# Mamba block and block-quantised gated feed-forward, each followed by a norm

A Trainium2 kernel in raw Bass, and a series of changes to it. Each change is traced through the code, then its result is given.

The kernel works through two sequences in chunks of 512 rows, alternating sides, and each chunk passes through 16 state steps. In a step the tensor engine replicates the B and C rows, the scalar engine copies the C row into `c_row`, the vector engine runs the scan, and gpsimd, or for two states of the last chunk the vector engine, weighs the result into a four-slot `prod` ring that the tensor engine sums into `y_bank`. Two pairs of products per chunk are added on gpsimd first, so that the tensor engine reads them as one. Work on neighbouring chunks, such as the next convolution, the earlier output projection, norms and feed-forward, is placed at fixed steps of the same loop. Counting semaphores, most with targets computed from the chunk and state indices, order the engines and the DMAs.

## The inputs

The reference program's inputs, by name, type and shape:

~~~text
L0_attn_x: float32 [2, 2048, 128]
L0_attn_W_in: float32 [128, 512]
L0_attn_conv_w: float32 [256, 1, 4]
L0_attn_conv_b: float32 [256]
L0_attn_W_x: float32 [256, 33]
L0_attn_A_log: float32 [256, 16]
L0_attn_D_param: float32 [256]
L0_attn_dt_bias: float32 [256]
L0_attn_W_out: float32 [256, 128]
L0_ffn_w_gate: float32 [352, 128]
L0_ffn_w_up: float32 [352, 128]
L0_ffn_w_down: float32 [128, 352]
~~~

## The kernel

This version passes the check below. Parts that the changes do not touch are left out, as marked.

~~~python
from contextlib import ExitStack
import concourse.bass as bass
from concourse import mybir
F32 = mybir.dt.float32
BF16 = mybir.dt.bfloat16
I32 = mybir.dt.int32
ALU = mybir.AluOpType
ACT = mybir.ActivationFunctionType
AX_X = mybir.AxisListType.X
P = 128
T = 512
TT = T // P
DM = 128
NH = 2
DI = NH * P
NS = 16
NTAP = 4
HALO = NTAP - 1
FI = 352
FJ = -(-FI // P)
FP = FJ * P
QB = 16
XBLK = TT * DM // QB
HBLK = TT * FI // QB
WCOLS = 2 * FP + FI
EPS = 1e-5
EXPONENT = 0x7F800000
HALF_BIT = 0x00400000
MAGIC = float(2 ** 22)
SHRINK = 1.0 + 2.0 ** -22
N_DECAY, N_DRIVE, N_H, N_CROW, N_PROD = 4, 4, 4, 4, 4
VEC_STATES = (13, 15)
PAIRED = (2, 8)
LOOK = 2
LAG = 2
WARM_UP = 18
WARM_UP_MORE = 5
HID_STEPS = (1, 2, 3, 4, 5, 6, 7, 10)
HID_PLACES = ((3, 0), (3, 1), (3, 2), (4, 0), (4, 1), (4, 2), (5, 0), (8, 0))
X1_PLACES = ((10, 2), (10, 2), (10, 2), (10, 2), (11, 0), (11, 1), (11, 2), (12, 2))
WEIGHT_PLACES = ((5, 0), (5, 1), (5, 2), (6, 0), (6, 2), (7, 0), (7, 2), (8, 0), (8, 2), (9, 2))
NORM1_PLACES = ((6, 1), (6, 2), (7, 0))
NORM2_PLACES = ((12, 2), (12, 2), (12, 2))
KEEP_LAG = 3
class Chunk:
    def __init__(self, block, side):
        self.block, self.side = block, side
        self.i = block * 2 + side
    def next(self):
        return Chunk(self.block, 1) if self.side == 0 else Chunk(self.block + 1, 0)
    def prev(self):
        return Chunk(self.block - 1, 1) if self.side == 0 else Chunk(self.block, 0)
def is_chunk(c, i):
    return isinstance(c.i, int) and c.i == i
def due(count):
    return not isinstance(count, int) or count > 0
def mamba_ffn_program(nc, x, W_in, conv_w, conv_b, W_x, A_log, D_param, dt_bias, W_out,
                      w_gate, w_up, w_down, eye, selector, out):
    n_seq, seq_len, _ = x.shape
    n_chunks = n_seq * seq_len // T
    assert n_seq == 2 and seq_len % T == 0 and n_chunks % 2 == 0
    ctx = ExitStack()
    with ctx:
        def sb(name, shape, dt=F32):
            return ctx.enter_context(nc.sbuf_tensor(name, shape, dt))
        def bank(name):
            return ctx.enter_context(nc.psum_tensor(name, [P, T], F32))
        def sem(name):
            return ctx.enter_context(nc.semaphore(name))
        ident = sb("ident", [P, P])
        sel = sb("sel", [3 * 2 * NS, 2 * NS, P], BF16)
        w_in = sb("w_in", [P, 2 * DI])
        taps_bc = sb("taps_bc", [P, DI, NTAP])
        w_conv = sb("w_conv", [P, NTAP, DI])
        conv_bias = sb("conv_bias", [P, NH])
        w_x = sb("w_x", [P, NH, 2 * NS + 1])
        w_dt = sb("w_dt", [P, NH, P])
        a_neg = sb("a_neg", [P, NH, NS])
        d_skip = sb("d_skip", [P, NH])
        dt_b = sb("dt_b", [P, NH])
        w_out = sb("w_out", [P, NH, DM])
        gate_t = sb("gate_t", [P, FP])
        up_t = sb("up_t", [P, FP])
        down_t = sb("down_t", [P, FJ, DM])
        zeros = sb("zeros", [P, T], BF16)
        minus_half = sb("minus_half", [P, TT])
        eps = sb("eps", [P, TT])
        minus_one = sb("minus_one", [P, TT])
        x_rows = sb("x_rows", [P, 2, TT, DM])
        x_t = sb("x_t", [P, 2, HALO + T])
        xc = sb("xc", [P, 2, NH, T])
        silu_z = sb("silu_z", [P, 2, NH, T])
        bc_rest = sb("bc_rest", [2 * NS, T])
        bc_mid = sb("bc_mid", [2 * NS, T], BF16)
        bc_parts = sb("bc_parts", [3 * 2 * NS, 2, T], BF16)
        dt_in = sb("dt_in", [P, NH, T])
        dt_e = sb("dt_e", [P, NH, T])
# ... lines 98 to 133 left out
        loaded = sem("loaded")
        loaded_ffn = sem("loaded_ffn")
        zeros_ready = sem("zeros_ready")
        ws_pool = sem("ws_pool")
# ... lines 138 to 181 left out
        rstd1 = sem("rstd1")
        shift1 = sem("shift1")
        x1_ready = sem("x1_ready")
        qx = sem("qx")
        qx_turned = sem("qx_turned")
        qxt_ready = sem("qxt_ready")
        gate_done = sem("gate_done")
        up_done = sem("up_done")
        gate_ready = sem("gate_ready")
        hid_ready = sem("hid_ready")
        qh = sem("qh")
        qh_turned = sem("qh_turned")
        qht_ready = sem("qht_ready")
        down_done = sem("down_done")
        res2 = sem("res2")
        bn2 = sem("bn2")
        mv2 = sem("mv2")
        var2 = sem("var2")
        mean2 = sem("mean2")
        rstd2 = sem("rstd2")
        shift2 = sem("shift2")
        rows_ready = sem("rows_ready")
        stored = sem("stored")
        def steps(c, s):
            return c.i * NS + (s + 1)
        def by_vector(c, s):
            return is_chunk(c, n_chunks - 1) and s in VEC_STATES
        def pool_prods(c, s):
            return c.i * NS + sum(not by_vector(c, t) for t in range(s + 1))
        def vec_prods(c, s):
            return sum(by_vector(c, t) for t in range(s + 1))
        def pairs(c, s):
            return c.i * len(PAIRED) + sum(t <= s for t in PAIRED)
        def back(c, s, n):
            s -= n
            while s < 0:
                c, s = c.prev(), s + NS
            if isinstance(c.i, int) and c.i < 0:
                return None
            return c, s
        def ahead(c, s, n):
            s += n
            while s >= NS:
                c, s = c.next(), s - NS
            return c, s
        up_bank = (w_bank[1], w_bank[2], w_bank[0], w_bank[1])
        gate_bank = (w_bank[0], w_bank[1], w_bank[2], w_bank[0])
        turn_qh_bank = (w_bank[2],) * FJ
        conv_bank = z_bank = (w_bank[0], w_bank[1])
        bc_bank, r_bank, turn_x_bank, turn_qx_bank = w_bank[0], w_bank[1], w_bank[2], w_bank[2]
        out_bank, down_bank = w_bank[2], w_bank[0]
        last_turn_qh_bank = (b_bank[0], b_bank[1], c_bank)
        last_down_bank = y_bank[1]
        def run(eng, body, tail):
            half = n_chunks // 2
            body(Chunk(-1, 1), True, False, False, False)
            body(Chunk(0, 0), True, True, False, False)
            body(Chunk(0, 1), True, True, True, False)
            body(Chunk(1, 0), True, True, True, True)
            with eng.Fori(1, half - 1, 1) as j:
                body(Chunk(j, 1), True, True, True, True)
                body(Chunk(j + 1, 0), True, True, True, True)
            body(Chunk(half - 1, 1), False, True, True, True)
            tail(Chunk(half - 1, 1), Chunk(half - 1, 0))
        n_loads, n_loads_ffn = 8, 7
        block = ctx.enter_context(nc.Block())
        @block.sync
        def _(sp):
            def load(dst, src, slow=False, to=loaded):
                sp.dma_start(dst, src, allow_slow_non_contiguous=slow).then_inc(to, 16)
            def load_rows(k):
                if due(k.i - 1):
                    sp.wait_ge(x_turned, k.i - 1)
                sp.dma_start(x_rows[:, k.side], rows_of(x, k)).then_inc(x_in[k.side], 16)
            def store(k):
                sp.wait_ge(rows_ready, k.i + 1)
                sp.dma_start(rows_of(out, k), out_rows[:, :, :]).then_inc(stored, 16)
            def rows_of(t, k):
                return t[k.side, bass.ds(k.block * T, T), :].rearrange("(t p) d -> p t d", p=P)
            load_rows(Chunk(0, 0))
            load(ident[:, :], eye)
            load(taps_bc[:, :, :], conv_w.rearrange("d o k -> o d k").broadcast_to([P, DI, NTAP]))
            load(w_in[:, :], W_in)
            load(conv_bias[:, :], conv_b.rearrange("(h p) -> p h", p=P), slow=True)
            load(w_x[:, :, :], W_x.rearrange("(h p) n -> p h n", p=P))
            load(dt_b[:, :], dt_bias.rearrange("(h p) -> p h", p=P), slow=True)
            load(a_neg[:, :, :], A_log.rearrange("(h p) n -> p h n", p=P))
            load(sel[:, :, :], selector)
            load_rows(Chunk(0, 1))
            load(d_skip[:, :], D_param.rearrange("(h p) -> p h", p=P), slow=True, to=loaded_ffn)
            load(w_out[:, :, :], W_out.rearrange("(h p) n -> p h n", p=P), to=loaded_ffn)
            load(w_raw[:, 2 * FP:WCOLS], w_down, to=loaded_ffn)
            sp.wait_ge(ws_pool, 5)
            full = FI // P * P
            for n, w in enumerate((w_gate, w_up)):
                load(w_raw[:, n * FP:n * FP + full].rearrange("p (j d) -> p j d", d=DM),
                     w[0:full, :].rearrange("(j p) d -> p j d", p=P), to=loaded_ffn)
                load(w_raw[0:FI - full, n * FP + full:(n + 1) * FP], w[full:FI, :], to=loaded_ffn)
            def body(c, A, B, C, D):
                n, m, q = c.next(), c.prev(), c.prev().prev()
                if A and due(n.i - 1):
                    load_rows(n)
                if C:
                    if due(m.i):
                        sp.wait_ge(res1, m.i)
                    sp.dma_start(x_res[:, :, :], rows_of(x, m)).then_inc(xr_in, 16)
                if D and not is_chunk(q, 0):
                    store(q.prev())
            def tail(m, q):
                sp.wait_ge(res1, m.i)
                sp.dma_start(x_res[:, :, :], rows_of(x, m)).then_inc(xr_in, 16)
                store(q.prev())
                store(q)
                store(m)
            run(sp, body, tail)
            sp.wait_ge(stored, 16 * (n_chunks + 1))
        @block.tensor
        def _(pe):
            mm, turn = nc.tensor.matmul, nc.tensor.transpose
            def warm_up(n_products):
                for _ in range(n_products):
                    mm(w_bank[0][:, :], zeros[:, 0:P], zeros[:, :], start=True, stop=True)
            pe.wait_ge(zeros_ready, 1)
            warm_up(WARM_UP)
            pe.wait_ge(loaded, 16 * n_loads)
            def turn_weights():
                pe.wait_ge(ws_vec, SETUP_Q)
                pe.wait_ge(xt_ready, 2)
                pe.wait_ge(v_ready, 2)
                pe.wait_ge(bc_r1, 2)
                for n in range(3):
                    for j in range(FJ):
                        last = turn(w_bank[n][:, j * P:(j + 1) * P],
                                    w_quant[:, (n * FJ + j) * P:(n * FJ + j + 1) * P], ident[:, :])
                    last.then_inc(ws_pe, 1)
            def turn_x(k):
                if due(k.i):
                    pe.wait_ge(xt_ready, k.i)
                if due(k.i - 2):
                    pe.wait_ge(hid_ready, (k.i - 3) * TT + 2)
                pe.wait_ge(x_in[k.side], (k.block + 1) * 16)
                for t in range(TT):
                    last = turn(turn_x_bank[:, t * P:(t + 1) * P], x_rows[:, k.side, t], ident[:, :])
                last.then_inc(x_turned, 1)
            def conv(k, half, first):
                if first == 0 and due(k.i):
                    if half == 0:
                        pe.wait_ge(bc_r1, k.i)
                    else:
                        pe.wait_ge(v_ready, k.i)
                if first == 0 and due(k.i - 2):
                    pe.wait_ge(hid_ready, (k.i - 3) * TT + 3 + half)
                pe.wait_ge(xt_ready, k.i + 1)
                if is_chunk(k, 0) and half == 0 and first == 0:
# ... lines 336 to 341 left out
            def z(k, half):
                pe.wait_ge(xc_ready, k.i * NH + half + 1)
                mm(z_bank[half][:, :], w_in[:, DI + half * P:DI + (half + 1) * P], x_t[:, k.side, HALO:HALO + T],
                   start=True, stop=True).then_inc(z_done, 1)
            def bc(k):
                pe.wait_ge(xc_ready, (k.i + 1) * NH)
# ... lines 348 to 360 left out
            def rows(c, s):
                if s == 0:
                    pe.wait_ge(bc_ready, c.i + 1)
                if p := back(c, s, 2):
                    pe.wait_ge(drive_ready, steps(*p))
                mm(b_bank[s % 2][:, :], sel[:, s], bc_parts[:, c.side], start=True, stop=True).then_inc(b_rep, 1)
                if p := back(c, s, 1):
                    pe.wait_ge(c_ready, steps(*p))
                mm(c_bank[:, :], sel[:, NS + s], bc_parts[:, c.side], start=True, stop=True).then_inc(c_rep, 1)
            def add(c, s):
                if s + 1 in PAIRED:
                    return
                if s == 0 and due(c.i):
                    pe.wait_ge(y_out, c.i)
                if s in PAIRED:
                    pe.wait_ge(paired, pairs(c, s))
                elif by_vector(c, s):
                    pe.wait_ge(vec_prod, vec_prods(c, s))
                else:
                    pe.wait_ge(pool_prod, pool_prods(c, s))
                for half in range(NH):
                    last = mm(y_bank[half][:, :], ident[:, :], prod[:, ring_of["prod"](c, s), half],
                              start=s == 0, stop=s == NS - 1)
                last.then_inc(summed, 2 if s in PAIRED else 1)
            def add_skip(c):
                pe.wait_ge(skip_ready, c.i + 1)
                for half in range(NH):
                    mm(y_bank[half][:, :], ident[:, :], y_gated[:, half], start=False, stop=False)
# ... lines 389 to 399 left out
            def turn_qx(m, B):
                if B and due(m.i):
                    pe.wait_ge(qht_ready, m.i * FJ)
                pe.wait_ge(qx, (m.i + 1) * QSTEPS)
                for t in range(TT):
                    last = turn(turn_qx_bank[:, t * P:(t + 1) * P], x1_q[:, t], ident[:, :])
                last.then_inc(qx_turned, 1)
            def gate_proj(m, t):
                mm(gate_bank[t][:, 0:FI], x1_qt[:, t * P:(t + 1) * P], gate_t[:, 0:FI],
                   start=True, stop=True).then_inc(gate_done, 1)
            def up_proj(m, t):
                mm(up_bank[t][:, 0:FI], x1_qt[:, t * P:(t + 1) * P], up_t[:, 0:FI],
                   start=True, stop=True).then_inc(up_done, 1)
            def gate_0_1_2(m, A, B):
                if not B:
                    pe.wait_ge(hid_ready, m.i * TT)
                elif due(m.i):
                    pe.wait_ge(res2, m.i)
                else:
                    pe.wait_ge(bc_r1, m.i + 3)
                if A:
                    pe.wait_ge(v_ready, m.i + 3)
                elif B:
                    pe.wait_ge(hid_ready, m.i * TT)
                pe.wait_ge(qxt_ready, m.i + 1)
                gate_proj(m, 0)
                gate_proj(m, 1)
                gate_proj(m, 2)
# ... lines 428 to 434 left out
            def up_2_3(q):
                pe.wait_ge(gate_ready, q.i * TT + 4)
                up_proj(q, 2)
                pe.wait_ge(hid_ready, q.i * TT + 1)
                up_proj(q, 3)
            def turn_qh(q, j, B):
                if B:
                    if j == 0:
                        pe.wait_ge(res1, q.i + 2)
                    else:
                        pe.wait_ge(qht_ready, q.i * FJ + j)
                elif j == 0:
                    pe.wait_ge(drive_ready, n_chunks * NS)
                    pe.wait_ge(c_ready, n_chunks * NS)
                    pe.wait_ge(qht_ready, q.i * FJ)
                pe.wait_ge(qh, (q.i + 1) * QSTEPS)
                bank = (turn_qh_bank if B else last_turn_qh_bank)[j]
                for t in range(TT):
                    last = turn(bank[:, t * P:(t + 1) * P], hid_q[:, t, j * P:(j + 1) * P], ident[:, :])
                last.then_inc(qh_turned, 1)
            def down(q, A, B):
                if A:
                    pe.wait_ge(bc_r1, q.i + 4)
                if not B:
                    pe.wait_ge(y_out, n_chunks)
                    pe.wait_ge(res2, q.i)
                pe.wait_ge(qht_ready, (q.i + 1) * FJ)
                bank = down_bank if B else last_down_bank
                for t in range(TT):
                    for j in range(FJ):
                        last = mm(bank[:, t * P:(t + 1) * P], hid_qt[:, j, t * P:(t + 1) * P], down_t[:, j],
                                  start=j == 0, stop=j == FJ - 1)
                last.then_inc(down_done, 1)
            def body(c, A, B, C, D):
                n, m, q = c.next(), c.prev(), c.prev().prev()
                for s in range(NS):
                    if B:
                        if s == 0 and is_chunk(c, 0):
                            for first in range(LOOK):
                                rows(c, first)
                        if s + LOOK < NS or A:
                            rows(*ahead(c, s, LOOK))
                    if D and s == 0: gate_3_up_0_1(q)
                    if D and s == 1: up_2_3(q)
                    if s == 0 and is_chunk(c, 1): turn_weights()
                    if s == 1 and is_chunk(c, 1):
                        pe.wait_ge(ws_act, 2 + 3)
                    if A and s == 2: turn_x(n)
                    if A and not B and s == 2: warm_up(WARM_UP_MORE)
                    if A and s == 3: conv(n, 0, 0)
                    if A and s == 4: conv(n, 0, 2)
                    if C and s == 5: out_proj(m, A)
                    if A and s == 6: conv(n, 1, 0)
                    if A and s == 7: conv(n, 1, 2)
                    if A and s == 8:
                        z(n, 0)
                        z(n, 1)
                    if A and s == 9: bc(n)
                    if A and s == 10: r(n)
                    if D and s == 8: turn_qh(q, 0, B)
                    if D and s == 9: turn_qh(q, 1, B)
                    if D and s == 10: turn_qh(q, 2, B)
                    if D and s == 11: down(q, A, B)
                    if C and s == 13: turn_qx(m, B)
                    if C and s == 15: gate_0_1_2(m, A, B)
                    if B and s == 14: add_skip(c)
                    p = back(c, s, LAG)
                    if p and B:
                        add(*p)
            def tail(m, q):
                for s in range(NS - LAG, NS):
                    add(m, s)
                gate_3_up_0_1(q)
                up_2_3(q)
                out_proj(m, False)
                turn_qx(m, False)
                gate_0_1_2(m, False, False)
                gate_3_up_0_1(m)
                up_2_3(m)
                for k in (q, m):
                    for j in range(FJ):
                        turn_qh(k, j, False)
                    down(k, False, False)
            run(pe, body, tail)
        @block.scalar
        def _(act):
            fn = nc.scalar.activation
            act.wait_ge(loaded, 16 * n_loads)
            fn(a_neg[:, :, :], a_neg[:, :, :], ACT.Exp).then_inc(ws_act, 1)
            act.wait_ge(ws_act, 1)
            nc.scalar.mul(a_neg[:, :, :], a_neg[:, :, :], -1.0).then_inc(ws_act, 1)
            act.wait_ge(ws_act, 2)
            act.wait_ge(ws_vec, 3)
            def keep_weights():
                act.wait_ge(ws_pe, 3)
                nc.scalar.copy(gate_t[:, :], w_bank[0][:, 0:FP]).then_inc(ws_act, 1)
                nc.scalar.copy(up_t[:, :], w_bank[1][:, 0:FP]).then_inc(ws_act, 1)
                nc.scalar.copy(down_t[:, :, :],
                               w_bank[2][:, 0:FP].rearrange("p (j d) -> p j d", d=DM)).then_inc(ws_act, 1)
            def keep_x(k):
                if due((k.i - 1) * NH):
                    act.wait_ge(conv_done, (k.i - 1) * NH)
                if due((k.i - 1) * NH):
                    act.wait_ge(z_done, (k.i - 1) * NH)
                if due(k.i - 1):
                    act.wait_ge(xt_ready, k.i - 1)
                nc.scalar.copy(x_t[:, k.side, 0:HALO], x_t[:, k.side, T:T + HALO]).then_inc(halo_moved, 1)
                act.wait_ge(halo_moved, k.i + 1)
                act.wait_ge(x_turned, k.i + 1)
                nc.scalar.copy(x_t[:, k.side, HALO:HALO + T], turn_x_bank[:, :]).then_inc(xt_ready, 1)
            def silu_x(k, half):
                act.wait_ge(conv_done, k.i * NH + half + 1)
                if due(k.i - 1):
                    act.wait_ge(skip_ready, k.i - 1)
                    act.wait_ge(u_ready, k.i - 1)
                fn(xc[:, k.side, half], conv_bank[half][:, :], ACT.Silu,
                   bias=conv_bias[:, half:half + 1]).then_inc(xc_ready, 1)
            def silu_of_z(k, half):
                act.wait_ge(z_done, k.i * NH + half + 1)
                if due(k.i - 1):
                    act.wait_ge(y_ready, k.i - 1)
                fn(silu_z[:, k.side, half], z_bank[half][:, :], ACT.Silu).then_inc(z_ready, 1)
            def first_part(k):
                act.wait_ge(bc_done, k.i + 1)
                if not (isinstance(k.i, int) and k.i < 2):
                    if due((k.i - 1) * NS):
                        act.wait_ge(c_rep, (k.i - 1) * NS)
                    if due((k.i - 1) * NS):
                        act.wait_ge(b_rep, (k.i - 1) * NS)
                nc.scalar.copy(bc_parts[0:2 * NS, k.side], bc_bank[0:2 * NS, :]).then_inc(bc_hi, 1)
# ... lines 565 to 571 left out
            def second_part(k):
                act.wait_ge(bc_r1, k.i + 1)
                if due(k.i):
                    act.wait_ge(bc_ready, k.i)
                nc.scalar.copy(bc_mid[:, :], bc_rest[:, :]).then_inc(bc_mi, 1)
                nc.scalar.copy(bc_parts[2 * NS:4 * NS, k.side], bc_rest[:, :]).then_inc(bc_mi, 1)
# ... lines 578 to 592 left out
                last.then_inc(decay_ready, 1)
                act.wait_ge(c_rep, steps(c, s))
                if p := back(c, s, N_CROW):
                    if by_vector(*p):
                        act.wait_ge(vec_prod, vec_prods(*p))
                    else:
                        act.wait_ge(pool_prod, pool_prods(*p))
                nc.scalar.copy(c_row[:, ring_of["c_row"](c, s)], c_bank[:, :]).then_inc(c_ready, 1)
            def keep_state(c, s):
                act.wait_ge(h_ready, steps(c, s))
                nc.scalar.copy(state[:, c.side, :, s], h[:, ring_of["h"](c, s), :, T - 1]).then_inc(state_kept, 1)
            def skip(c):
                if due(c.i):
                    act.wait_ge(o_done, c.i)
                for half in range(NH):
                    last = fn(y_gated[:, half], xc[:, c.side, half], ACT.Identity, scale=d_skip[:, half:half + 1])
                last.then_inc(skip_ready, 1)
            def y_from_psum(m):
                act.wait_ge(summed, (m.i + 1) * NS)
                for half in range(NH):
                    last = nc.scalar.copy(y_gated[:, half], y_bank[half][:, :])
                last.then_inc(y_out, 1)
            def silu_gate(m, t):
                act.wait_ge(gate_done, m.i * TT + t + 1)
                if due(m.i * TT):
                    act.wait_ge(hid_ready, m.i * TT)
                fn(gate[:, t], gate_bank[t][:, 0:FI], ACT.Silu).then_inc(gate_ready, 1)
            def keep_qx(m):
                act.wait_ge(qx_turned, m.i + 1)
                if due(m.i * TT):
                    act.wait_ge(up_done, m.i * TT)
                nc.scalar.copy(x1_qt[:, :], turn_qx_bank[:, :]).then_inc(qxt_ready, 1)
            def norm(k, which, rows, dst, shift_sem, free, free_count, done):
                act.wait_ge(shift_sem, k.i + 1)
                if due(free_count):
                    act.wait_ge(free, free_count)
                for t in range(TT):
                    last = fn(dst[:, t], rows[:, t], ACT.Identity, scale=rstd[:, which, t:t + 1],
                              bias=shift[:, which, t:t + 1])
                last.then_inc(done, 1)
            def norm1(k):
                norm(k, 0, s1_rows, x1[:, k.side], shift1, res2, k.i - 1, x1_ready)
            def norm2(k):
                norm(k, 1, s2_rows, out_rows, shift2, stored, (k.i + 1) * 16, rows_ready)
            def keep_qh(q, j, B):
                act.wait_ge(qh_turned, q.i * FJ + j + 1)
                if due(q.i):
                    act.wait_ge(down_done, q.i)
                nc.scalar.copy(hid_qt[:, j], (turn_qh_bank if B else last_turn_qh_bank)[j][:, :]).then_inc(qht_ready, 1)
            def exp_tables():
                nc.scalar.preload_act_table_set("natural_log_exp_and_others")
            exp_tables()
            def body(c, A, B, C, D):
                n, m, q = c.next(), c.prev(), c.prev().prev()
                for s in range(NS):
                    if B:
                        step(c, s)
                        if p := back(c, s, KEEP_LAG):
                            keep_state(*p)
                    if D and s == 1:
                        for t in range(TT):
                            silu_gate(q, t)
                        exp_tables()
                    if D and not is_chunk(q, 0) and s == 2: norm2(q.prev())
                    if C and s == 4: y_from_psum(m)
                    if B and s == 13: skip(c)
                    if s == 2 and is_chunk(c, 1): keep_weights()
                    if A and s == 4: keep_x(n)
                    if A and s == 9:
                        silu_x(n, 0)
                        silu_x(n, 1)
                        silu_of_z(n, 0)
                        silu_of_z(n, 1)
                        exp_tables()
                    if C and s == 10: norm1(m)
                    if D and s == 10: keep_qh(q, 0, B)
                    if A and s == 11:
                        first_part(n)
                    if D and s == 12: keep_qh(q, 2, B)
                    if A and s == 12:
                        dt_raw(n)
                        if not B:
                            second_part(n)
                        softplus(n)
                    if D and s == 11: keep_qh(q, 1, B)
                    if A and B and s == 13: second_part(n)
                    if C and s == 15: keep_qx(m)
            def tail(m, q):
                for t in range(TT):
                    silu_gate(q, t)
                norm2(q.prev())
                y_from_psum(m)
                norm1(m)
                keep_qx(m)
                for t in range(TT):
                    silu_gate(m, t)
                for k in (q, m):
                    for j in range(FJ):
                        keep_qh(k, j, False)
                    norm2(k)
            run(act, body, tail)
        @block.vector
        def _(vec):
            V = nc.vector
            def quantise(step, q, base, src, blocks, dst, spread_n, buffers=(q_n, q_m, q_scale, q_inv)):
                width = blocks * QB
                n_, m_ = buffers[0][:, 0:width], buffers[1][:, 0:width]
                scale, inv = buffers[2][:, 0:blocks], buffers[3][:, 0:blocks]
                by_block = lambda t: t.rearrange("p (b k) -> p b k", k=QB)
                if step > 1:
                    vec.wait_ge(q, base + step - 1)
                if step == 1:
                    V.tensor_reduce(scale, by_block(src), AX_X, ALU.max, apply_absolute_value=True).then_inc(q, 1)
                if step == 2:
                    V.tensor_scalar(scale, scale, 1.0 / 6.0, 1e-12, ALU.mult, ALU.max).then_inc(q, 1)
                if step == 3:
                    V.tensor_scalar(inv, scale, SHRINK, None, ALU.mult).then_inc(q, 1)
                if step == 4:
                    V.reciprocal(inv, inv).then_inc(q, 1)
                if step == 5:
                    V.tensor_tensor(by_block(n_), by_block(src), inv.unsqueeze(2).broadcast_to([P, blocks, QB]),
                                    ALU.mult).then_inc(q, 1)
                if step == 6:
                    V.tensor_scalar(m_.bitcast(I32), n_.bitcast(I32), EXPONENT, HALF_BIT,
                                    ALU.bitwise_and, ALU.bitwise_or).then_inc(q, 1)
                if step == 7:
                    V.tensor_scalar(m_, m_, 1.5, MAGIC, ALU.max, ALU.mult).then_inc(q, 1)
                if step == 8:
                    V.tensor_tensor(n_, n_, m_, ALU.add).then_inc(q, 1)
                if step == 9:
# ... lines 723 to 725 left out
            def shape_scale(t, blocks, shape):
                return t[:, 0:blocks].unsqueeze(2).broadcast_to([P, blocks, QB]) if shape is by_blocks else \
                    t[:, 0:blocks].rearrange("p (t b) -> p t b", t=TT).unsqueeze(3).broadcast_to(
                        [P, TT, blocks // TT, QB])
            def by_blocks(t):
                return t.rearrange("p (b k) -> p b k", k=QB)
            def by_tiles(t):
                return t.rearrange("p (t b k) -> p t b k", t=TT, k=QB)
            V.memset(state[:, :, :, :], 0.0).then_inc(ws_vec, 1)
            V.memset(x_t[:, :, T:T + HALO], 0.0).then_inc(ws_vec, 1)
            V.memset(hid_q[:, :, :], 0.0).then_inc(ws_vec, 1)
            vec.wait_ge(loaded, 16 * n_loads)
            for tap in range(NTAP):
                last = V.tensor_tensor(w_conv[:, tap], w_in[:, 0:DI], taps_bc[:, :, tap], ALU.mult)
            last.then_inc(ws_vec, 1)
            assert SETUP_0 == 4
            def quantise_weights(step):
                if step == 1:
                    vec.wait_ge(loaded_ffn, 16 * n_loads_ffn)
                if step == 10:
                    vec.wait_ge(ws_pool, 6)
                quantise(step, ws_vec, SETUP_0, w_raw[:, :], WCOLS // QB, by_blocks(w_quant[:, 0:WCOLS]), by_blocks)
# ... lines 748 to 810 left out
            def third_part(k):
                vec.wait_ge(bc_mi, (k.i + 1) * 2)
                V.tensor_tensor(bc_parts[4 * NS:6 * NS, k.side], bc_rest[:, :], bc_mid[:, :],
                                ALU.subtract).then_inc(bc_ready, 1)
            def softplus(k):
                vec.wait_ge(sp_ln, k.i + 1)
                if due(k.i - 1):
                    vec.wait_ge(decay_ready, (k.i - 1) * NS)
                V.scalar_tensor_tensor(dt[:, k.side], dt_in[:, :, :], 0.0, dt_e[:, :, :], ALU.max,
                                       ALU.add).then_inc(dt_ready, 1)
            def dt_times_x(k):
                vec.wait_ge(dt_ready, k.i + 1)
                vec.wait_ge(xc_ready, (k.i + 1) * NH)
                V.tensor_tensor(u[:, k.side], dt[:, k.side], xc[:, k.side], ALU.mult).then_inc(u_ready, 1)
            def gate_y(m):
                vec.wait_ge(y_out, m.i + 1)
                vec.wait_ge(z_ready, (m.i + 1) * NH)
                V.tensor_tensor(y_gated[:, :, :], y_gated[:, :, :], silu_z[:, m.side], ALU.mult).then_inc(y_ready, 1)
            def add_rows(k, bank, done, other, rows, rows_read, res):
                vec.wait_ge(done, k.i + 1)
                if due(k.i):
                    vec.wait_ge(rows_read, k.i)
                V.tensor_tensor(rows[:, :, :], bank[:, :].rearrange("p (t d) -> p t d", d=DM),
                                other, ALU.add).then_inc(res, 1)
            def row_stats(k, rows, res, bn):
                vec.wait_ge(res, k.i + 1)
                for t in range(TT):
                    V.bn_stats(stats[:, t], rows[:, t]).then_inc(bn, 1)
            def mean_and_variance(k, which, bn, mv):
                vec.wait_ge(bn, (k.i + 1) * TT)
                V.memset(wait_carrier[:, :], 0.0)
                for t in range(TT):
                    V.bn_aggr(mean_var[:, which, t], stats[:, t]).then_inc(mv, 1)
            def norm1_stats(m, part):
                if part == 0:
                    vec.wait_ge(xr_in, (m.i + 1) * 16)
                    add_rows(m, out_bank, o_done, x_res[:, :, :], s1_rows, x1_ready, res1)
                if part == 1: row_stats(m, s1_rows, res1, bn1)
                if part == 2: mean_and_variance(m, 0, bn1, mv1)
            def norm2_stats(q, part, B):
                if part == 0:
                    add_rows(q, down_bank if B else last_down_bank, down_done, x1[:, q.side], s2_rows, rows_ready, res2)
                if part == 1: row_stats(q, s2_rows, res2, bn2)
                if part == 2: mean_and_variance(q, 1, bn2, mv2)
            def hidden(m, t):
                vec.wait_ge(up_done, m.i * TT + t + 1)
                vec.wait_ge(gate_ready, m.i * TT + t + 1)
                V.tensor_tensor(hid[:, t], gate[:, t], up_bank[t][:, 0:FI], ALU.mult).then_inc(hid_ready, 1)
            def between(c, A, C, D, s, place):
# ... lines 860 to 882 left out
                if D:
                    for part, where in enumerate(NORM2_PLACES):
                        if at == where: norm2_stats(q, part, True)
            def body(c, A, B, C, D):
                if not B:
                    bc_rest1(c.next())
                    third_part(c.next())
                    softplus(c.next())
                    dt_times_x(c.next())
                    return
                if is_chunk(c, 0):
                    drive_step(c, 0)
                for s in range(NS):
                    if s + 1 < NS or A:
                        drive_step(*ahead(c, s, 1))
                    between(c, A, C, D, s, 0)
                    scan_step(c, s, 0)
                    between(c, A, C, D, s, 1)
                    scan_step(c, s, 1)
                    if by_vector(c, s):
                        weigh(c, s)
                    between(c, A, C, D, s, 2)
            def tail(m, q):
                gate_y(m)
                for t in range(TT):
                    hidden(q, t)
                quantise_hid(1, q)
                for part in range(3):
                    norm1_stats(m, part)
                for step in range(2, 8):
                    quantise_hid(step, q)
                for step in range(1, QSTEPS + 1):
                    quantise_x1(step, m, True, last=True)
                quantise_hid(10, q)
                for t in range(TT):
                    hidden(m, t)
                for step in range(1, 6):
                    quantise_hid(step, m, last=True)
                for part in range(3):
                    norm2_stats(q, part, False)
                for step in range(6, QSTEPS + 1):
                    quantise_hid(step, m)
                for part in range(3):
                    norm2_stats(m, part, False)
            run(vec, body, tail)
        @block.gpsimd
        def _(pool):
            G = nc.gpsimd
            G.memset(zeros[:, :], 0.0).then_inc(zeros_ready, 1)
            pool.wait_ge(loaded, 16 * n_loads)
            for half in range(NH):
                last = G.tensor_copy(w_dt[:, half], w_x[:, half, 2 * NS:2 * NS + 1].broadcast_to([P, P]))
# ... lines 935 to 949 left out
            def pair(c, s):
                pool.wait_ge(pool_prod, pool_prods(c, s))
                total = prod[:, ring_of["prod"](c, s)]
                G.tensor_tensor(total, total, prod[:, ring_of["prod"](c, s - 1)], ALU.add).then_inc(paired, 1)
# ... lines 954 to 965 left out
            def round_up(q, base, blocks):
                n_, m_ = q_n[:, 0:blocks * QB], q_m[:, 0:blocks * QB]
                pool.wait_ge(q, base + 7)
                G.tensor_tensor(n_, n_, m_, ALU.add).then_inc(q, 1)
            def round_down(q, base, blocks):
                n_, m_ = q_n[:, 0:blocks * QB], q_m[:, 0:blocks * QB]
                pool.wait_ge(q, base + 8)
                G.tensor_tensor(n_, n_, m_, ALU.subtract).then_inc(q, 1)
# ... lines 974 to 980 left out
            def gate_y(m):
                pool.wait_ge(y_out, m.i + 1)
                pool.wait_ge(z_ready, (m.i + 1) * NH)
                G.tensor_tensor(y_gated[:, :, :], y_gated[:, :, :], silu_z[:, m.side], ALU.mult).then_inc(y_ready, 1)
            def body(c, A, B, C, D):
                n, m, q = c.next(), c.prev(), c.prev().prev()
                for s in range(NS):
                    if B and not by_vector(c, s):
                        weigh(c, s)
                    if B and s in PAIRED:
                        pair(c, s)
                    if C and s == 2: gate_y(m)
                    if B and D and s == 4: round_up(qh, q.i * QSTEPS, HBLK)
                    if B and D and s == 5: round_down(qh, q.i * QSTEPS, HBLK)
                    if C and s == 6: inverse_deviation(m, 0, mv1, var1, mean1, rstd1, shift1, x1_ready)
                    if B and C and s == 10:
                        round_up(qx, m.i * QSTEPS, XBLK)
                        round_down(qx, m.i * QSTEPS, XBLK)
                    if D and s == 12: inverse_deviation(q, 1, mv2, var2, mean2, rstd2, shift2, rows_ready)
                    if A and B and s == 12: dt_times_x(n)
            def tail(m, q):
                inverse_deviation(m, 0, mv1, var1, mean1, rstd1, shift1, x1_ready)
                round_up(qh, q.i * QSTEPS, HBLK)
                round_down(qh, q.i * QSTEPS, HBLK)
                inverse_deviation(q, 1, mv2, var2, mean2, rstd2, shift2, rows_ready)
                inverse_deviation(m, 1, mv2, var2, mean2, rstd2, shift2, rows_ready)
            run(pool, body, tail)
QSTEPS = 10
SETUP_0 = 4
SETUP_Q = SETUP_0 + QSTEPS
RINGS = {"decay": N_DECAY, "drive": N_DRIVE, "h": N_H, "c_row": N_CROW, "prod": N_PROD}
ring_of = {name: (lambda c, s, n=n: s % n) for name, n in RINGS.items()}
_INS = ["L0_attn_x", "L0_attn_W_in", "L0_attn_conv_w", "L0_attn_conv_b", "L0_attn_W_x", "L0_attn_A_log",
        "L0_attn_D_param", "L0_attn_dt_bias", "L0_attn_W_out", "L0_ffn_w_gate", "L0_ffn_w_up", "L0_ffn_w_down"]
def kernel(**inputs):
# ... lines 1016 to 1021 left out
    def give(name, a):
        arrays[name] = np.ascontiguousarray(a)
        args.append(nc.dram_tensor(name, a.shape, mybir.dt.from_np(a.dtype), kind="ExternalInput").ap())
# ... lines 1025 to 1028 left out
    pick = np.tile(np.eye(rows, dtype=np.float32), (3, 1))
    give("selector", np.repeat(pick[:, :, None], P, axis=2).astype(ml_dtypes.bfloat16))
    shape = inputs["L0_attn_x"].shape
    out = nc.dram_tensor("out", shape, F32, kind="ExternalOutput").ap()
# ... lines 1033 to 1036 left out
~~~

## The check

Each version is built for the chip and then run in the instruction-level simulator with its race detector on. The run must end, and the outputs must be finite and agree with the reference within bounds. A version can fail by a data race (a PSUM bank conflict among them), a semaphore race, a deadlock, NaN or inf, wrong values, a read of memory that it has not written, or a refusal by the build. The simulator fills memory that was never written with NaN and refuses most reads of bytes that still belong to an earlier tile.

## Change 1, to the kernel above

~~~diff
--- before.py
+++ after.py
@@ -497,7 +497,7 @@
                     if D and s == 11: down(q, A, B)
                     if C and s == 13: turn_qx(m, B)
                     if C and s == 15: gate_0_1_2(m, A, B)
-                    if B and s == 14: add_skip(c)
+                    if B and s == 12: add_skip(c)
                     p = back(c, s, LAG)
                     if p and B:
                         add(*p)
@@ -655,7 +655,7 @@
                         exp_tables()
                     if D and not is_chunk(q, 0) and s == 2: norm2(q.prev())
                     if C and s == 4: y_from_psum(m)
-                    if B and s == 13: skip(c)
+                    if B and s == 6: skip(c)
                     if s == 2 and is_chunk(c, 1): keep_weights()
                     if A and s == 4: keep_x(n)
                     if A and s == 9:
~~~

The change moves `skip` from step 13 to step 6 on the scalar engine and `add_skip` from step 14 to step 12 on the tensor engine. Two things are to be checked: whether the wait on `o_done` in `skip` can be met with the scalar engine held at step 6, and whether `skip` in the first chunk is ordered after the load of `d_skip`.

`out_proj(m, A)` stands at step 5 of the tensor queue, behind `rows(c, 7)`, which waits for `c_ready` at `steps(c, 6)`. The scalar engine gives that count in `step(c, 6)`, which its body calls ahead of `skip(c)`. `y_from_psum(m)` at step 4 has already raised `y_out`, which `add(c, 0)` needs. The wait on `o_done` can be met, and in chunk 0 `due(c.i)` removes it.

In chunk 0, then, `skip` has no wait of its own. The load of `d_skip` counts on `loaded_ffn`, so the scalar engine's opening wait for 128 on `loaded` does not cover it. The scan counts asked for by step 6 are `h_ready` 4 in `keep_state` for state 3 and `c_rep` 7, behind which `rows` needs `drive_ready` 5. The vector engine's share of that work is issued in its steps 0 to 3. Its wait on `loaded_ffn` is in `quantise_weights`, whose first entry in `WEIGHT_PLACES` is `(5, 0)`. All those counts can be reached with the load still in flight, so reading `scale=d_skip[:, half:half + 1]` races with the DMA write.

Verdict: it fails with a data race.

Result: the version failed with a data race.

~~~text
RaceCondition: Single-core race (core 0)
READ(d_skip) without proper synchronization with prior op WRITE(d_skip) that updates loaded_ffn to 16, but this READ only waited on loaded_ffn >= 0. The prior op is SDMA packets on HWDGE queue of SP (qSPDynamicHW) engines 0,1,2,3,4,5,6,7,8,9,10,11,12,13,14,15 (#10 on engine 0).
Prior Instruction I-62 :  SP DMACopy out=[dt.float32@d_skip_set:[[2, 128], [1, 2], [1, 1]]] in=[dt.float32@in_L0_attn_D_param_set:[[1, 128], [128, 2], [1, 1]]] queue=qSPDynamicHW mode=Copy oob_is_err=True cce_op=AluOpType.bypass single_packet=False ant_dge_precooked=True  update:S[loaded_ffn]+=16
Current Instruction I-1726 : ACT Activation out=[dt.float32@y_gated_set:[[1024, 128], [1, 512]]] in=[dt.float32@xc_set:[[2048, 128], [1, 512]], 0, dt.float32@d_skip_set:[[2, 128], [1, 1]], 0] func=ActivationFunctionType.Identity 
~~~

## Change 2, to the kernel above

~~~diff
--- before.py
+++ after.py
@@ -30,7 +30,7 @@
 SHRINK = 1.0 + 2.0 ** -22
 N_DECAY, N_DRIVE, N_H, N_CROW, N_PROD = 4, 4, 4, 4, 4
 VEC_STATES = (13, 15)
-PAIRED = (2, 8)
+PAIRED = (3, 8)
 LOOK = 2
 LAG = 2
 WARM_UP = 18
@@ -243,7 +243,7 @@
                 body(Chunk(j + 1, 0), True, True, True, True)
             body(Chunk(half - 1, 1), False, True, True, True)
             tail(Chunk(half - 1, 1), Chunk(half - 1, 0))
-        n_loads, n_loads_ffn = 8, 7
+        n_loads, n_loads_ffn = 9, 6
         block = ctx.enter_context(nc.Block())
         @block.sync
         def _(sp):
@@ -264,11 +264,11 @@
             load(w_in[:, :], W_in)
             load(conv_bias[:, :], conv_b.rearrange("(h p) -> p h", p=P), slow=True)
             load(w_x[:, :, :], W_x.rearrange("(h p) n -> p h n", p=P))
+            load(d_skip[:, :], D_param.rearrange("(h p) -> p h", p=P), slow=True)
             load(dt_b[:, :], dt_bias.rearrange("(h p) -> p h", p=P), slow=True)
             load(a_neg[:, :, :], A_log.rearrange("(h p) n -> p h n", p=P))
             load(sel[:, :, :], selector)
             load_rows(Chunk(0, 1))
-            load(d_skip[:, :], D_param.rearrange("(h p) -> p h", p=P), slow=True, to=loaded_ffn)
             load(w_out[:, :, :], W_out.rearrange("(h p) n -> p h n", p=P), to=loaded_ffn)
             load(w_raw[:, 2 * FP:WCOLS], w_down, to=loaded_ffn)
             sp.wait_ge(ws_pool, 5)
@@ -497,7 +497,7 @@
                     if D and s == 11: down(q, A, B)
                     if C and s == 13: turn_qx(m, B)
                     if C and s == 15: gate_0_1_2(m, A, B)
-                    if B and s == 14: add_skip(c)
+                    if B and s == 12: add_skip(c)
                     p = back(c, s, LAG)
                     if p and B:
                         add(*p)
@@ -654,8 +654,8 @@
                             silu_gate(q, t)
                         exp_tables()
                     if D and not is_chunk(q, 0) and s == 2: norm2(q.prev())
-                    if C and s == 4: y_from_psum(m)
-                    if B and s == 13: skip(c)
+                    if C and s == 3: y_from_psum(m)
+                    if B and s == 8: skip(c)
                     if s == 2 and is_chunk(c, 1): keep_weights()
                     if A and s == 4: keep_x(n)
                     if A and s == 9:
~~~

The change moves the `d_skip` load from `loaded_ffn` to `loaded`, adjusts both load counts, pairs state 3 instead of 2, and runs `y_from_psum`, `skip` and `add_skip` earlier. Two things are to be checked: whether every slot of `prod` keeps its product until `pair` and `add` have read it, and whether `loaded` orders the `d_skip` load before the first `skip`.

`pair(c, 3)` waits for `pool_prod` at `pool_prods(c, 3)`, so products 2 and 3 have landed before slot 2 is added into slot 3. `add` returns for states 2 and 7, reads slot 1 directly for state 1, and for state 3 waits for `paired` at `2 * c.i + 1`. On `summed`, states 0, 1 and 3 bring the chunk's count to 1, 2 and 4, so `steps(c, s)` is still reached only after state s has been read. Slot 2 has its last reader on gpsimd, `pair(c, 3)`, and `weigh(c, 6)` waits for `summed` at `steps(c, 2)`, which `add(c, 3)` gives only behind its wait for `paired`. Twelve single adds and two that count 2 give 16, the number `y_from_psum` expects, and the last, `add(m, 15)`, stands at tensor step 1, ahead of `add(c, 0)`, which waits for `y_out`.

Nine loads count on `loaded`, and `16 * n_loads` is 144, which needs all nine. The scalar engine passes that wait before its first activation, and `skip` follows in its queue. `loaded_ffn` gets six loads, 96, equal to `16 * n_loads_ffn`. By step 8 the scalar engine has seen `c_rep` for state 8, issued at tensor step 6, behind `out_proj` at step 5, so `o_done` arrives. `add_skip` waits for `skip_ready`.

Verdict: it passes the check.

Result: the version passed the check.

## Change 3, on top of change 2

~~~diff
--- before.py
+++ after.py
@@ -30,7 +30,7 @@
 SHRINK = 1.0 + 2.0 ** -22
 N_DECAY, N_DRIVE, N_H, N_CROW, N_PROD = 4, 4, 4, 4, 4
 VEC_STATES = (13, 15)
-PAIRED = (3, 8)
+PAIRED = (2, 8)
 LOOK = 2
 LAG = 2
 WARM_UP = 18
@@ -654,8 +654,8 @@
                             silu_gate(q, t)
                         exp_tables()
                     if D and not is_chunk(q, 0) and s == 2: norm2(q.prev())
-                    if C and s == 3: y_from_psum(m)
-                    if B and s == 8: skip(c)
+                    if C and s == 4: y_from_psum(m)
+                    if B and s == 6: skip(c)
                     if s == 2 and is_chunk(c, 1): keep_weights()
                     if A and s == 4: keep_x(n)
                     if A and s == 9:
~~~

The change pairs state 2 again instead of state 3, returns `y_from_psum` to step 4, and moves `skip` from step 8 to step 6. Two things are to be checked: whether `out_proj` can raise `o_done` while the scalar engine waits in `skip` at step 6, and whether `add`, `pair` and the `summed` increments agree on which states are paired.

`add(c, 0)`, the last item of tensor step 2, waits for `y_out` at `c.i`. `y_from_psum(m)` raises it at scalar step 4. To get there the scalar engine needs `c_rep` for state 4, and `rows(c, 4)` stands at the top of tensor step 2, ahead of that `add`. `turn_x(n)` is ahead of it too, so `keep_x(n)` at step 4 can also go on and serve `conv` at tensor steps 3 and 4. `rows` for states 5, 6 and 7 then need `c_ready` for states 4, 5 and 6, all given before `skip(c)` because `step(c, 6)` comes first in scalar step 6. `out_proj(m, A)` follows `rows(c, 7)`, so the scalar wait closes no circle.

`PAIRED` is read by every user. `add` drops states 1 and 7; `pair` adds slot 1 into slot 2 and, for state 8, slot 3 into slot 0. `pairs` asks `paired` for `2 * c.i + 1` and `2 * c.i + 2`. Fourteen adds remain, two counting 2, so `summed` gains 16 per chunk, exactly the `NS` for which `y_from_psum` waits.

Verdict: it passes the check.

Result: the version passed the check.

## Change 4, on top of change 3

~~~diff
--- before.py
+++ after.py
@@ -243,7 +243,7 @@
                 body(Chunk(j + 1, 0), True, True, True, True)
             body(Chunk(half - 1, 1), False, True, True, True)
             tail(Chunk(half - 1, 1), Chunk(half - 1, 0))
-        n_loads, n_loads_ffn = 9, 6
+        n_loads, n_loads_ffn = 8, 7
         block = ctx.enter_context(nc.Block())
         @block.sync
         def _(sp):
@@ -264,7 +264,6 @@
             load(w_in[:, :], W_in)
             load(conv_bias[:, :], conv_b.rearrange("(h p) -> p h", p=P), slow=True)
             load(w_x[:, :, :], W_x.rearrange("(h p) n -> p h n", p=P))
-            load(d_skip[:, :], D_param.rearrange("(h p) -> p h", p=P), slow=True)
             load(dt_b[:, :], dt_bias.rearrange("(h p) -> p h", p=P), slow=True)
             load(a_neg[:, :, :], A_log.rearrange("(h p) n -> p h n", p=P))
             load(sel[:, :, :], selector)
~~~

The change deletes the `d_skip` load counted on `loaded` and sets `n_loads` and `n_loads_ffn` to 8 and 7. Two things are to be checked: whether the loads issued on `loaded_ffn` can bring it to `16 * n_loads_ffn`, and whether `d_skip` is written before `skip` reads it as a scale.

On `loaded_ffn` the sync engine issues `w_out`, the `w_down` part of `w_raw`, and two loads each for `w_gate` and `w_up`. That is six loads, 96 increments, against `16 * n_loads_ffn`, now 112. The vector engine's wait in step 1 of `quantise_weights` can never pass. This is one fault, but its place in `WEIGHT_PLACES` is `(5, 0)`, and a blocked engine is a deadlock only once the others have nothing left to do.

The version it starts from fills `d_skip` with one load, the line that the diff deletes; the sync engine's list of loads no longer names it. The eight loads left on `loaded` do meet 128, so the scalar engine starts. In chunk 0 `due(c.i)` is false and `skip` at step 6 waits for nothing. The counts before it, `h_ready` 4 and `c_rep` 7 with `drive_ready` 5 behind it, need the vector engine no further than its step 3, ahead of the blocked wait. So `skip` runs and takes `scale=d_skip[:, half:half + 1]` from bytes that were never written, while other engines can still move.

Verdict: it reads memory that it has not written, or goes out of bounds.

Result: the version read memory that it had not written, or went out of bounds.

~~~text
RuntimeError: Attempt to read data for sbuf tensor d_skip (id: 15) accessed memory that's uninitialized
~~~

## Change 5, on top of change 2

~~~diff
--- before.py
+++ after.py
@@ -30,7 +30,7 @@
 SHRINK = 1.0 + 2.0 ** -22
 N_DECAY, N_DRIVE, N_H, N_CROW, N_PROD = 4, 4, 4, 4, 4
 VEC_STATES = (13, 15)
-PAIRED = (3, 8)
+PAIRED = (2, 8)
 LOOK = 2
 LAG = 2
 WARM_UP = 18
@@ -243,7 +243,7 @@
                 body(Chunk(j + 1, 0), True, True, True, True)
             body(Chunk(half - 1, 1), False, True, True, True)
             tail(Chunk(half - 1, 1), Chunk(half - 1, 0))
-        n_loads, n_loads_ffn = 9, 6
+        n_loads, n_loads_ffn = 8, 7
         block = ctx.enter_context(nc.Block())
         @block.sync
         def _(sp):
@@ -655,7 +655,7 @@
                         exp_tables()
                     if D and not is_chunk(q, 0) and s == 2: norm2(q.prev())
                     if C and s == 3: y_from_psum(m)
-                    if B and s == 8: skip(c)
+                    if B and s == 7: skip(c)
                     if s == 2 and is_chunk(c, 1): keep_weights()
                     if A and s == 4: keep_x(n)
                     if A and s == 9:
~~~

The change pairs state 2 instead of state 3, sets `n_loads` and `n_loads_ffn` to 8 and 7, and moves `skip` from step 8 to step 7. Two things are to be checked: whether a wait for `16 * n_loads` on `loaded` covers every load issued there, and whether the loads issued on `loaded_ffn` can bring it to `16 * n_loads_ffn`.

Nine loads count on `loaded`: `ident`, `taps_bc`, `w_in`, `conv_bias`, `w_x`, `d_skip`, `dt_b`, `a_neg` and `sel`, 144 increments in all. `16 * n_loads` is now 128. The sync engine issues all nine without a wait between them. The Trainium skill's page "DMA: Bandwidth & Descriptors" explains that each DMA's engines post their increments independently, and that the increments of a later DMA can fill a count meant for an earlier one. After its memsets the vector engine does `vec.wait_ge(loaded, 16 * n_loads)` and then multiplies `w_in` by `taps_bc` into `w_conv`. With `sel` contributing 16, the count 128 is reachable while either operand has not landed. The wait can be met by different sets of loads, which is a semaphore race, and on a chip `w_conv` could be built from stale bytes.

`loaded_ffn` receives `w_out`, the `w_down` part and four loads of `w_gate` and `w_up`: 96 against `16 * n_loads_ffn`, 112. That wait in `quantise_weights` can never pass, a second fault. It comes later, since the vector engine stands at the `loaded` wait before its scan loop starts.

Verdict: it fails with a semaphore race.

Result: the version failed with a semaphore race.

~~~text
SemaphoreRace: DVE (I-3054) waits for semaphore $100 loaded >= 128, which can be met by SP (I-53) (incremented it to 16), SP (I-54) (incremented it to 32), SP (I-55) (incremented it to 48), SP (I-56) (incremented it to 64), SP (I-57) (incremented it to 80), SP (I-58) (incremented it to 96), SP (I-59) (incremented it to 112), SP (I-60) (incremented it to 128) and also by SP (I-54) (incremented it to 32), SP (I-55) (incremented it to 48), SP (I-56) (incremented it to 64), SP (I-57) (incremented it to 80), SP (I-58) (incremented it to 96), SP (I-59) (incremented it to 112), SP (I-60) (incremented it to 128), SP (I-61) (incremented it to 144): on hardware the wait may pass after either.
~~~

## Change 6, on top of change 2

~~~diff
--- before.py
+++ after.py
@@ -30,7 +30,7 @@
 SHRINK = 1.0 + 2.0 ** -22
 N_DECAY, N_DRIVE, N_H, N_CROW, N_PROD = 4, 4, 4, 4, 4
 VEC_STATES = (13, 15)
-PAIRED = (3, 8)
+PAIRED = (2, 8)
 LOOK = 2
 LAG = 2
 WARM_UP = 18
@@ -497,7 +497,7 @@
                     if D and s == 11: down(q, A, B)
                     if C and s == 13: turn_qx(m, B)
                     if C and s == 15: gate_0_1_2(m, A, B)
-                    if B and s == 12: add_skip(c)
+                    if B and s == 14: add_skip(c)
                     p = back(c, s, LAG)
                     if p and B:
                         add(*p)
@@ -655,7 +655,7 @@
                         exp_tables()
                     if D and not is_chunk(q, 0) and s == 2: norm2(q.prev())
                     if C and s == 3: y_from_psum(m)
-                    if B and s == 8: skip(c)
+                    if B and s == 7: skip(c)
                     if s == 2 and is_chunk(c, 1): keep_weights()
                     if A and s == 4: keep_x(n)
                     if A and s == 9:
~~~

The change pairs state 2 instead of state 3, moves `skip` from step 8 to step 7, and moves `add_skip` from step 12 to step 14. Two things are to be checked: whether `y_gated` holds the output of `skip` unchanged until `add_skip` has read it, and whether `out_proj` can raise `o_done` while the scalar engine waits in `skip` at step 7.

`skip(c)` writes `y_gated` at scalar step 7 and raises `skip_ready` to `c.i + 1`, for which `add_skip(c)` waits at tensor step 14. The next scalar write is `y_from_psum(c)` at step 3 of the following chunk, or in `tail` for the last chunk, behind `summed` at `(c.i + 1) * NS`. With pairs at 2 and 8, twelve single adds and two that count 2 make that 16, and the last is `add(c, 15)` at tensor step 1 of that chunk or in `tail`. Matmuls complete in program order, as the Trainium skill's page "TensorE: Matmul & The Clock Gate" states, so `add_skip` has read by then. `gate_y(c)` waits for the `y_out` which follows that write, so it is later still.

`add(c, 0)` at the end of tensor step 2 needs `y_out`, and `y_from_psum(m)` gives it at scalar step 3, for which `rows(c, 3)` and `add(m, 15)` at tensor step 1 suffice on the tensor queue. To reach `skip` the scalar engine runs `step(c, 7)`, which needs `c_rep` from `rows(c, 7)` at tensor step 5. The next item on the tensor queue is `out_proj(m, A)`, with the scalar's `y_out` and `z_ready` for chunk m already given, so `o_done` rises.

Verdict: it passes the check.

Result: the version passed the check.
